# A change to a kernel

A Trainium2 kernel in raw Bass. Each change is traced through the code before it is run; then its result is given, and at the end why.

## The kernel

This version passes the check below.

~~~python
import concourse.bass as bass
from concourse import mybir
from contextlib import ExitStack
def dlrm_tower(nc, ids, picked_ids, dense, tables, w1_pairs, w1_dense, b1, w2, b2, w3, out):
    fp32 = mybir.dt.float32
    fp32r = mybir.dt.float32r
    int32 = mybir.dt.int32
    ALU = mybir.AluOpType
    ACT = mybir.ActivationFunctionType
    P = 128
    BATCH = out.shape[1]
    TILES = BATCH // P
    D = dense.shape[1]
    NT = len(tables)
    NF = NT + 1
    QUAD = 4
    NS = picked_ids.shape[0]
    TS = TILES - picked_ids.shape[1] // P
    picked_tables = tables[NT - NS:]
    TROWS = 125
    CHUNKS = [tbl.shape[0] // TROWS for tbl in picked_tables]
    KMAX = max(CHUNKS)
    MADE = [n - 1 for n in CHUNKS]
    SLOTS = 12
    LOADS = 3
    PARTS = 3
    SHIFTS = NF // 2
    PITCH = NF + SHIFTS
    KI = 9
    KP = NF // KI
    H1, H2 = w1_dense.shape[1], w2.shape[1]
    M1, M2 = H1 // P, H2 // P
    BLK = 32
    QUADRANTS = P // BLK
    def quads(t):
        n = NF if t < TS else NF - NS
        return [range(f, min(f + QUAD, n)) for f in range(0, n, QUAD)]
    STEPS = {
        (0, "start"): [("select", 0)],
        (0, 1): [("select", 1)],
        (0, 2): [("select", 2)],
        (0, 3): [("select", 3)],
        (0, 4): [("select", 4)],
        (0, 5): [("select", 5)],
        (0, 6): [("select", 6)],
        (0, "gram"): [("select", 7), ("pairs", 0), ("dense", 0)],
        (1, 0): [("layer1", 0), ("select", 8)],
        (1, 4): [("layer2", 0)],
        (2, 0): [("layer3", 0)],
        (2, 1): [("pairs", 1), ("dense", 1)],
        (2, 2): [("layer1", 1)],
        (2, 4): [("layer2", 1)],
        (3, 0): [("layer3", 1)],
        (3, 1): [("pairs", 2), ("dense", 2)],
        (3, 2): [("layer1", 2)],
        (3, 3): [("layer2", 2)],
        (3, "gram"): [("dense", 3), ("warm", 7), ("pairs", 3), ("layer3", 2), ("layer1", 3), ("layer2", 3), ("layer3", 3)],
    }
    def steps_after(t, q):
        return STEPS.get((t, q), [])
    RING = 3
    turn = {}
    for t, q in [(0, "start")] + [(t, q) for t in range(TILES) for q in [*range(len(quads(t))), "mid", "gram"]]:
        if q in range(len(quads(t))):
            turn["quad", t, q] = len(turn)
        for step in steps_after(t, q):
            if step[0] in ("select", "layer3"):
                turn[step] = len(turn)
    ctx = ExitStack()
    with ctx:
        def sb(name, shape, dt=fp32):
            return ctx.enter_context(nc.sbuf_tensor(name, shape, dt))
        def ps(name, shape):
            return ctx.enter_context(nc.psum_tensor(name, shape, fp32))
        def sem(name):
            return ctx.enter_context(nc.semaphore(name))
        ids_sb = sb("ids_sb", [P, TILES, NT], mybir.dt.int32)
        dense_sb = sb("dense_sb", [P, TILES, D])
        emb = [sb(f"emb{t}", [P, quads(t)[-1][-1], D]) for t in range(TILES)]
        identity = sb("identity", [P, P])
        feat_t = sb("feat_t", [P, TILES, P * NF + BLK - NF])
        feat_v = feat_t[:, :, 0:P * NF].rearrange("p t (b f) -> p t b f", f=NF)
        pairs = sb("pairs", [P, BLK * PITCH])
        packed = sb("packed", [P, 2, NF * SHIFTS])
        pairs_t = sb("pairs_t", [KI * SHIFTS, KP, P])
        h1_t = sb("h1_t", [P, M1, P])
        h2_t = sb("h2_t", [P, TILES, M2, P])
        ids_all = sb("ids_all", [P, LOADS, (TILES - TS) * P], int32)
        row_int = [sb(f"row_int{k}", [TROWS, k], int32) for k in sorted(set(CHUNKS))]
        row_of = {k: sb(f"row_of{k}", [TROWS, k]) for k in sorted(set(CHUNKS))}
        table_raw = sb("table_raw", [TROWS, LOADS, KMAX * D])
        table_hi = sb("table_hi", [TROWS, PARTS, KMAX * D], fp32r)
        table_lo = sb("table_lo", [TROWS, PARTS, KMAX * D], fp32r)
        distance = sb("distance", [TROWS, 2, (TILES - TS) * P])
        last_hot = sb("last_hot", [TROWS, 2, (TILES - TS) * P], fp32r)
        one_hot = sb("one_hot", [TROWS, SLOTS, (TILES - TS) * P], fp32r)
        y_row = sb("y_row", [1, BATCH])
        w1p_sb = sb("w1p_sb", [KI * SHIFTS, KP, H1])
        w1d_sb = sb("w1d_sb", [P, H1])
        w2_sb = sb("w2_sb", [P, M1, H2])
        w3_sb = sb("w3_sb", [P, M2])
        b1_sb = sb("b1_sb", [P, M1])
        b2_sb = sb("b2_sb", [P, M2])
        ring = [ps(f"ring{i}", [P, QUAD, P]) for i in range(RING)]
        gram_ps = ps("gram_ps", [P, BLK, BLK])
        pairs_t_ps = ps("pairs_t_ps", [P, QUAD, P])
        mlp_ps = [ps(f"mlp_ps{i}", [P, QUAD, P]) for i in range(2)]
        h1_ps = [mlp_ps[m % 2][:, m // 2, :] for m in range(M1)]
        h2_ps = [mlp_ps[0][:, M1 // 2, :], pairs_t_ps[:, KP, :]]
        ids_in = sem("ids_in")
        dense_in = sem("dense_in")
        weights_in = sem("weights_in")
        identity_zero = sem("identity_zero")
        identity_ready = sem("identity_ready")
        tail_zero = sem("tail_zero")
        gathered = [[sem(f"gathered_{t}_{q}") for q in range(len(quads(t)))] for t in range(TILES)]
        ring_filled = sem("ring_filled")
        ring_copied = sem("ring_copied")
        rows_numbered = sem("rows_numbered")
        row_of_ready = sem("row_of_ready")
        ids_all_in = [sem(f"ids_all_in{i}") for i in range(LOADS)]
        table_in = [sem(f"table_in{i}") for i in range(LOADS)]
        hi_ready = sem("hi_ready")
        lo_ready = sem("lo_ready")
        one_hot_ready = sem("one_hot_ready")
        one_hot_used = sem("one_hot_used")
        ids_all_used = sem("ids_all_used")
        distance_ready = sem("distance_ready")
        last_hot_ready = sem("last_hot_ready")
        gram_ready = sem("gram_ready")
        pairs_ready = sem("pairs_ready")
        packed_ready = sem("packed_ready")
        pairs_transposed = sem("pairs_transposed")
        pairs_t_ready = sem("pairs_t_ready")
        h1_summed = sem("h1_summed")
        h1_ready = [sem("h1_ready_dve"), sem("h1_ready_act")]
        h2_summed = sem("h2_summed")
        h2_ready = [sem("h2_ready_dve"), sem("h2_ready_act")]
        y_out = sem("y_out")
        block = ctx.enter_context(nc.Block())
        @block.sync
        def _(sp):
            sp.dma_start(ids_sb[:], ids).then_inc(ids_in, 16)
            def load_table(s):
                if s >= LOADS:
                    sp.wait_ge(ids_all_used, s - LOADS + 1)
                    sp.wait_ge(last_hot_ready, s - LOADS + 1)
                sp.dma_start(ids_all[:, s % LOADS, :],
                             picked_ids[s:s + 1, :].to_broadcast([P, picked_ids.shape[1]])).then_inc(
                                 ids_all_in[s % LOADS], 16)
                n = CHUNKS[s]
                rows = picked_tables[s].rearrange("(p k) d -> p (k d)", k=n)
                for a, b in ((0, 112), (112, TROWS)):
                    sp.dma_start(table_raw[a:b, s % LOADS, 0:n * D], rows[a:b, :]).then_inc(
                        table_in[s % LOADS], 16)
            load_table(0)
            sp.dma_start(dense_sb[:], dense.rearrange("(t p) d -> p t d", p=P)).then_inc(dense_in, 16)
            for s in range(1, NS):
                load_table(s)
                if s == LOADS + 2:
                    for dst, src in ((w1p_sb[:], w1_pairs), (w1d_sb[:], w1_dense),
                                     (w2_sb[:], w2.rearrange("(k p) n -> p k n", p=P)),
                                     (b1_sb[:], b1), (b2_sb[:], b2), (w3_sb[:], w3)):
                        sp.dma_start(dst, src).then_inc(weights_in, 16)
            sp.wait_ge(ring_copied, len(turn))
            sp.dma_start(out, y_row[:]).then_inc(y_out, 16)
            sp.wait_ge(y_out, 16)
        @block.gpsimd
        def _(pool):
            nc.gpsimd.memset(feat_t[:, :, P * NF:], 0.0).then_inc(tail_zero, 1)
            nc.gpsimd.memset(identity[:], 0.0).then_inc(identity_zero, 1)
            for rows in row_int:
                nc.gpsimd.iota(rows[:], pattern=[[1, rows.shape[1]]], base=0,
                               channel_multiplier=rows.shape[1]).then_inc(rows_numbered, 1)
            pool.wait_ge(identity_zero, 1)
            nc.gpsimd.affine_select(out=identity[:], in_=identity[:], compare_op=ALU.not_equal, fill=1.0,
                                    base=0, pattern=[[-1, P]], channel_multiplier=1).then_inc(identity_ready, 1)
            pool.wait_ge(ids_in, 16)
            for t in range(TILES):
                for q, features in enumerate(quads(t)):
                    for f in features:
                        if f > 0:
                            pool.indirect_dma_start(
                                emb[t][:, f - 1, :], None, tables[f - 1],
                                bass.IndirectOffsetOnAxis(ap=ids_sb[:, t, f - 1:f], axis=0),
                            ).then_inc(gathered[t][q], 16)
        @block.vector
        def _(dve):
            def make_one_hot(s):
                n, before = CHUNKS[s], sum(MADE[:s])
                dve.wait_ge(ids_all_in[s % LOADS], 16 * (s // LOADS + 1))
                for k in range(MADE[s]):
                    if k == (n - 2 if s == 0 else 2):
                        dve.wait_ge(hi_ready, s + 1)
                        nc.vector.tensor_tensor(table_lo[:, s % PARTS, 0:n * D], table_raw[:, s % LOADS, 0:n * D],
                                                table_hi[:, s % PARTS, 0:n * D].bitcast(fp32),
                                                ALU.subtract).then_inc(lo_ready, 1)
                    c = before + k
                    if c >= SLOTS:
                        dve.wait_ge(one_hot_used, c - SLOTS + 1)
                    last = nc.vector.tensor_scalar(one_hot[:, c % SLOTS, :], ids_all[0:TROWS, s % LOADS, :],
                                                   row_of[n][:, k:k + 1], None, ALU.is_equal)
                    last.then_inc(one_hot_ready, 1)
                dve.wait_ge(one_hot_ready, before + MADE[s])
                dve.wait_ge(lo_ready, s + 1)
                dve.sem_inc(ids_all_used, 1)
            def layer1(t):
                if t == 0:
                    dve.wait_ge(weights_in, 96)
                dve.wait_ge(h1_summed, 2 * t + 1)
                for m in range(0, M1, 2):
                    nc.vector.tensor_scalar(h1_t[:, m, :], h1_ps[m], b1_sb[:, m:m + 1], 0.0,
                                            ALU.add, ALU.max).then_inc(h1_ready[0], 1)
            def layer2(t):
                dve.wait_ge(h2_summed, M2 * t + 1)
                nc.vector.tensor_scalar(h2_t[:, t, 0, :], h2_ps[0], b2_sb[:, 0:1], 0.0,
                                        ALU.add, ALU.max).then_inc(h2_ready[0], 1)
            def take_steps(t, q):
                for step, i in steps_after(t, q):
                    if step == "select" and i + 1 < NS:
                        make_one_hot(i + 1)
                    if step == "layer1":
                        layer1(i)
                    if step == "layer2":
                        layer2(i)
            dve.wait_ge(rows_numbered, len(row_int))
            for rows in row_int:
                last = nc.vector.tensor_copy(row_of[rows.shape[1]][:], rows[:])
                last.then_inc(row_of_ready, 1)
            dve.wait_ge(row_of_ready, len(row_int))
            make_one_hot(0)
            take_steps(0, "start")
            for t in range(TILES):
                for q in range(len(quads(t))):
                    take_steps(t, q)
                take_steps(t, "mid")
                dve.wait_ge(gram_ready, t + 1)
                if t >= 1:
                    dve.wait_ge(packed_ready, t)
                by_j = gram_ps[:].rearrange("p g j -> p j g")
                to_j = pairs[:].rearrange("p (i j) -> p j i", j=PITCH)
                nc.vector.transpose(to_j[:, 1:NF, :], by_j[:, 1:NF, :])
                nc.vector.transpose(to_j[:, NF:PITCH, :], by_j[:, 0:SHIFTS, :]).then_inc(pairs_ready, 1)
                dve.wait_ge(pairs_ready, t + 1)
                if t >= 2:
                    dve.wait_ge(pairs_transposed, t - 1)
                rows = pairs[:, 1:1 + NF * (PITCH + 1)].rearrange("p (i s) -> p i s", i=NF)
                nc.vector.tensor_copy(packed[:, t % 2, :].rearrange("p (i s) -> p i s", i=NF),
                                      rows[:, :, 0:SHIFTS]).then_inc(packed_ready, 1)
                take_steps(t, "gram")
        @block.scalar
        def _(act):
            def round_table(s):
                act.wait_ge(table_in[s % LOADS], 32 * (s // LOADS + 1))
                if s >= PARTS:
                    act.wait_ge(ring_filled, turn["select", s - PARTS] + 1)
                nc.scalar.copy(table_hi[:, s % PARTS, 0:CHUNKS[s] * D],
                               table_raw[:, s % LOADS, 0:CHUNKS[s] * D]).then_inc(hi_ready, 1)
            def make_last_hot(s):
                k = CHUNKS[s] - 1
                act.wait_ge(ids_all_in[s % LOADS], 16 * (s // LOADS + 1))
                if s >= 2:
                    act.wait_ge(last_hot_ready, s - 1)
                nc.scalar.activation(distance[:, s % 2, :], ids_all[0:TROWS, s % LOADS, :], ACT.Square,
                                     bias=row_of[CHUNKS[s]][:, k:k + 1], scale=-1.0).then_inc(distance_ready, 1)
                act.wait_ge(distance_ready, s + 1)
                nc.scalar.activation(last_hot[:, s % 2, :], distance[:, s % 2, :], ACT.Relu,
                                     bias=1.0, scale=-1.0).then_inc(last_hot_ready, 1)
            def copy_selected(s):
                n = turn["select", s]
                act.wait_ge(ring_filled, n + 1)
                nc.scalar.copy(feat_v[:, TS:TILES, :, NF - NS + s],
                               ring[n % RING][:, 0:TILES - TS, :]).then_inc(ring_copied, 1)
            def copy_pairs(t):
                act.wait_ge(pairs_transposed, t + 1)
                nc.scalar.copy(pairs_t[:], pairs_t_ps[0:KI * SHIFTS, 0:KP, :]).then_inc(pairs_t_ready, 1)
            def layer1(t):
                if t == 0:
                    act.wait_ge(weights_in, 96)
                act.wait_ge(h1_summed, 2 * t + 2)
                for m in range(1, M1, 2):
                    nc.scalar.activation(h1_t[:, m, :], h1_ps[m], ACT.Relu,
                                         bias=b1_sb[:, m:m + 1]).then_inc(h1_ready[1], 1)
            def layer2(t):
                act.wait_ge(h2_summed, M2 * t + 2)
                nc.scalar.activation(h2_t[:, t, 1, :], h2_ps[1], ACT.Relu,
                                     bias=b2_sb[:, 1:2]).then_inc(h2_ready[1], 1)
            def layer3(t):
                n = turn["layer3", t]
                act.wait_ge(ring_filled, n + 1)
                nc.scalar.copy(y_row[:, t * P:(t + 1) * P], ring[n % RING][0:1, 0, :]).then_inc(ring_copied, 1)
            def take_steps(t, q):
                for step, i in steps_after(t, q):
                    if step == "select":
                        if i + 1 < NS:
                            make_last_hot(i + 1)
                        copy_selected(i)
                        if i + PARTS < NS:
                            round_table(i + PARTS)
                    if step == "pairs":
                        copy_pairs(i)
                    if step == "layer1":
                        layer1(i)
                    if step == "layer2":
                        layer2(i)
                    if step == "layer3":
                        layer3(i)
            act.wait_ge(row_of_ready, len(row_int))
            make_last_hot(0)
            for s in range(min(PARTS, NS)):
                round_table(s)
            take_steps(0, "start")
            for t in range(TILES):
                for q, features in enumerate(quads(t)):
                    n = turn["quad", t, q]
                    act.wait_ge(ring_filled, n + 1)
                    nc.scalar.copy(feat_v[:, t, :, features[0]:features[-1] + 1].rearrange("p b f -> p f b"),
                                   ring[n % RING][:, 0:len(features), :]).then_inc(ring_copied, 1)
                    take_steps(t, q)
                take_steps(t, "mid")
                take_steps(t, "gram")
        @block.tensor
        def _(pe):
            def ring_free(n):
                if n >= RING:
                    pe.wait_ge(ring_copied, n - RING + 1)
            def select(s):
                n, before = turn["select", s], sum(MADE[:s])
                ring_free(n)
                for k in range(CHUNKS[s]):
                    c = before + k
                    if k < MADE[s]:
                        pe.wait_ge(one_hot_ready, c + 1)
                        rows = one_hot[:, c % SLOTS, :]
                    else:
                        pe.wait_ge(last_hot_ready, s + 1)
                        rows = last_hot[:, s % 2, :]
                    if k == 0:
                        pe.wait_ge(hi_ready, s + 1)
                        pe.wait_ge(lo_ready, s + 1)
                    for part in (table_hi, table_lo):
                        last = nc.tensor.matmul(ring[n % RING][:, 0:TILES - TS, :],
                                                part[:, s % PARTS, k * D:(k + 1) * D], rows,
                                                start=(k == 0 and part is table_hi),
                                                stop=(k == CHUNKS[s] - 1 and part is table_lo))
                    last.then_inc(one_hot_used if k < MADE[s] else ring_filled, 1)
            def layer1_sum(m, weights, inputs, first=False, last=False):
                return nc.tensor.matmul(h1_ps[m], weights[:, m * P:(m + 1) * P], inputs,
                                        start=first and m < 2, stop=last, skip_group_check=True)
            BY_BANK = [*range(0, M1, 2), *range(1, M1, 2)]
            def transpose_pairs(t):
                pe.wait_ge(packed_ready, t + 1)
                if t >= 1:
                    pe.wait_ge(h2_ready[1], t)
                for k in range(KP):
                    last = nc.tensor.transpose(pairs_t_ps[0:KI * SHIFTS, k, :],
                                               packed[:, t % 2, KI * SHIFTS * k:KI * SHIFTS * (k + 1)],
                                               identity[:])
                last.then_inc(pairs_transposed, 1)
            def dense_part(t):
                if t == 0:
                    pe.wait_ge(weights_in, 96)
                for m in BY_BANK:
                    if t >= 1 and m < 2:
                        pe.wait_ge([h2_ready[0], h1_ready[1]][m], [t, (M1 // 2) * t][m])
                    layer1_sum(m, w1d_sb, feat_v[:, t, :, 0], first=True)
            def layer1(t):
                pe.wait_ge(pairs_t_ready, t + 1)
                for m in BY_BANK:
                    for k in range(KP):
                        last = layer1_sum(m, w1p_sb[:, k, :], pairs_t[:, k, :], last=(k == KP - 1))
                    if m >= M1 - 2:
                        last.then_inc(h1_summed, 1)
            def layer2(t):
                for half in range(2):
                    for m in range(M2):
                        for k in range(half, M1, 2):
                            if m == 0:
                                pe.wait_ge(h1_ready[half], (M1 // 2) * t + k // 2 + 1)
                            if m == 0 and k == 0:
                                pe.wait_ge(h1_ready[0], (M1 // 2) * (t + 1))
                            last = nc.tensor.matmul(h2_ps[m], w2_sb[:, k, m * P:(m + 1) * P], h1_t[:, k, :],
                                                    start=(k == 0), stop=(k == M1 - 1))
                        if half == 1:
                            last.then_inc(h2_summed, 1)
            def layer3(t):
                n = turn["layer3", t]
                ring_free(n)
                for k in range(M2):
                    pe.wait_ge(h2_ready[k], t + 1)
                    last = nc.tensor.matmul(ring[n % RING][0:1, 0, :], w3_sb[:, k:k + 1], h2_t[:, t, k, :],
                                            start=(k == 0), stop=(k == M2 - 1))
                last.then_inc(ring_filled, 1)
            def warm(count):
                n = turn["layer3", TILES - 2]
                ring_free(n)
                for _ in range(count):
                    nc.tensor.matmul(ring[n % RING][:, 0, :], identity[:], identity[:], start=True, stop=True)
            def take_steps(t, q):
                for step, i in steps_after(t, q):
                    {"select": select, "pairs": transpose_pairs, "dense": dense_part, "layer1": layer1,
                     "layer2": layer2, "layer3": layer3, "warm": warm}[step](i)
            take_steps(0, "start")
            pe.wait_ge(identity_ready, 1)
            pe.wait_ge(dense_in, 16)
            pe.wait_ge(tail_zero, 1)
            for t in range(TILES):
                for q, features in enumerate(quads(t)):
                    n = turn["quad", t, q]
                    pe.wait_ge(gathered[t][q], 16 * sum(1 for f in features if f > 0))
                    ring_free(n)
                    for k, f in enumerate(features):
                        rows = emb[t][:, f - 1, :] if f > 0 else dense_sb[:, t, :]
                        last = nc.tensor.transpose(ring[n % RING][:, k, :], rows, identity[:])
                    last.then_inc(ring_filled, 1)
                    take_steps(t, q)
                gathered_last = turn["quad", t, len(quads(t)) - 1]
                pe.wait_ge(ring_copied, 1 + (gathered_last if t < TS else max(gathered_last, turn.get(("select", NS - 1), 0))))
                if t >= 1:
                    pe.wait_ge(pairs_ready, t)
                for g in range(BLK):
                    if g == BLK // 2:
                        take_steps(t, "mid")
                    for c in range(QUADRANTS):
                        at = (BLK * c + g) * NF
                        last = nc.tensor.matmul(gram_ps[BLK * c:BLK * (c + 1), g, 0:NF],
                                                feat_t[:, t, at:at + BLK], feat_t[:, t, at:at + NF],
                                                start=True, stop=True)
                last.then_inc(gram_ready, 1)
                take_steps(t, "gram")
_TABLES = 26
_FEATURES = _TABLES + 1
_P = 128
_SELECTED = (6, 7, 9, 14, 16, 17, 18, 1, 5)
_SELECTED_FROM = 1
_ORDER = tuple(f for f in range(_TABLES) if f not in _SELECTED) + _SELECTED
def _pair_rows():
    import numpy as _np
    row = {}
    for a in range(_FEATURES):
        for b in range(a + 1, _FEATURES):
            row[a, b] = len(row)
    feature = (0,) + tuple(f + 1 for f in _ORDER)
    rows = []
    for i in range(_FEATURES):
        for s in range(1, _FEATURES // 2 + 1):
            rows.append(row[tuple(sorted((feature[i], feature[(i + s) % _FEATURES])))])
    return _np.array(rows)
def kernel(**inputs):
    import numpy as _np
    import concourse.bacc as _bacc
    from concourse import mybir as _mybir
    from concourse.bass_utils import run_bass_kernel_spmd as _run
    ids = _np.asarray(inputs["ids"])[:, list(_ORDER)]
    w1 = _np.asarray(inputs["W_top1"])
    batch = ids.shape[0]
    rows = _pair_rows()
    laid_out = {
        "ids": ids.reshape(batch // _P, _P, _TABLES).transpose(1, 0, 2),
        "picked_ids": ids[_SELECTED_FROM * _P:, _TABLES - len(_SELECTED):].T,
        "dense": _np.asarray(inputs["r_dense_features"]),
        "w1_pairs": w1[rows].reshape(3, len(rows) // 3, -1).transpose(1, 0, 2),
        "w1_dense": w1[len(rows):],
        "b1": _np.asarray(inputs["b_top1"]).reshape(-1, _P).T,
        "w2": _np.asarray(inputs["W_top2"]),
        "b2": _np.asarray(inputs["b_top2"]).reshape(-1, _P).T,
        "w3": _np.asarray(inputs["W_top3"]).reshape(-1, _P).T,
    }
    for f in range(_TABLES):
        laid_out[f"tbl_{f}"] = _np.asarray(inputs[f"tbl_{f}"])
    nc = _bacc.Bacc("TRN2", target_bir_lowering=False, num_devices=1)
    arrays, aps = {}, {}
    for name, a in laid_out.items():
        a = _np.ascontiguousarray(a)
        arrays[f"in_{name}_dram"] = a
        aps[name] = nc.dram_tensor(f"in_{name}_dram", a.shape, _mybir.dt.from_np(a.dtype),
                                   kind="ExternalInput").ap()
    out = nc.dram_tensor("out_dram", (1, batch), _mybir.dt.float32, kind="ExternalOutput").ap()
    dlrm_tower(nc, aps["ids"], aps["picked_ids"], aps["dense"], [aps[f"tbl_{f}"] for f in _ORDER],
               aps["w1_pairs"], aps["w1_dense"], aps["b1"], aps["w2"], aps["b2"], aps["w3"], out)
    r = _run(nc, [arrays], core_ids=[0])
    return r.results[0]["out_dram"].reshape(batch, 1)
~~~

## The check

Each version is built for the chip and then run in the instruction-level simulator with its race detector on. The run must end, and the outputs must be finite and agree with the reference within bounds. A version can fail by a data race, a semaphore race, a deadlock, NaN or inf, wrong values, a read of memory that it has not written, or a refusal by the build. The simulator fills memory that was never written with NaN and refuses most reads of bytes that still belong to an earlier tile.

## Change 1, to the kernel above

~~~diff
--- before.py
+++ after.py
@@ -42,23 +42,23 @@
         (0, 3): [("select", 3)],
         (0, 4): [("select", 4)],
         (0, 5): [("select", 5)],
-        (0, 6): [("select", 6)],
-        (0, "gram"): [("select", 7), ("pairs", 0), ("dense", 0)],
-        (1, 0): [("layer1", 0), ("select", 8)],
-        (1, 4): [("layer2", 0)],
-        (2, 0): [("layer3", 0)],
+        (0, "gram"): [("select", 6), ("pairs", 0), ("dense", 0), ("select", 7), ("layer1", 0)],
+        (1, 1): [("select", 8)],
+        (1, 2): [("layer2", 0), ("select", 9)],
+        (1, 4): [("layer3", 0)],
         (2, 1): [("pairs", 1), ("dense", 1)],
         (2, 2): [("layer1", 1)],
         (2, 4): [("layer2", 1)],
         (3, 0): [("layer3", 1)],
         (3, 1): [("pairs", 2), ("dense", 2)],
         (3, 2): [("layer1", 2)],
-        (3, 3): [("layer2", 2)],
-        (3, "gram"): [("dense", 3), ("warm", 7), ("pairs", 3), ("layer3", 2), ("layer1", 3), ("layer2", 3), ("layer3", 3)],
+        (3, 3): [("layer2", 2), ("dense", 3)],
+        (3, "gram"): [("warm", 9), ("pairs", 3), ("layer3", 2), ("layer1", 3), ("layer2", 3), ("layer3", 3)],
     }
     def steps_after(t, q):
         return STEPS.get((t, q), [])
     RING = 3
+    WARM_START = 20
     turn = {}
     for t, q in [(0, "start")] + [(t, q) for t in range(TILES) for q in [*range(len(quads(t))), "mid", "gram"]]:
         if q in range(len(quads(t))):
@@ -391,17 +391,20 @@
                     last = nc.tensor.matmul(ring[n % RING][0:1, 0, :], w3_sb[:, k:k + 1], h2_t[:, t, k, :],
                                             start=(k == 0), stop=(k == M2 - 1))
                 last.then_inc(ring_filled, 1)
-            def warm(count):
-                n = turn["layer3", TILES - 2]
+            def warm(count, n):
                 ring_free(n)
                 for _ in range(count):
                     nc.tensor.matmul(ring[n % RING][:, 0, :], identity[:], identity[:], start=True, stop=True)
             def take_steps(t, q):
                 for step, i in steps_after(t, q):
+                    if step == "warm":
+                        warm(i, turn["layer3", TILES - 2] if q == "gram" else turn["quad", t, q + 1])
+                        continue
                     {"select": select, "pairs": transpose_pairs, "dense": dense_part, "layer1": layer1,
-                     "layer2": layer2, "layer3": layer3, "warm": warm}[step](i)
+                     "layer2": layer2, "layer3": layer3}[step](i)
+            pe.wait_ge(identity_ready, 1)
+            warm(WARM_START, 0)
             take_steps(0, "start")
-            pe.wait_ge(identity_ready, 1)
             pe.wait_ge(dense_in, 16)
             pe.wait_ge(tail_zero, 1)
             for t in range(TILES):
@@ -431,7 +434,7 @@
 _TABLES = 26
 _FEATURES = _TABLES + 1
 _P = 128
-_SELECTED = (6, 7, 9, 14, 16, 17, 18, 1, 5)
+_SELECTED = (6, 7, 9, 14, 16, 17, 18, 1, 5, 11)
 _SELECTED_FROM = 1
 _ORDER = tuple(f for f in range(_TABLES) if f not in _SELECTED) + _SELECTED
 def _pair_rows():
~~~

### Trace

1. Hunks in the diff's order.
   - `STEPS`: select 6 moves from (0, 6) to (0, "gram"). layer1 0 moves to the end of (0, "gram"). select 8 moves to (1, 1). select 9 is new at (1, 2), beside layer2 0. layer3 0 moves to (1, 4). dense 3 moves to (3, 3). warm becomes 9. Touched: `turn`, the ring banks, `one_hot`, `last_hot`, `table_hi`, `table_lo` and the `mlp_ps` banks.
   - `WARM_START = 20`, and `warm(count, n)` takes its ring index.
   - `take_steps` on PE handles "warm". The `identity_ready` wait moves ahead of a new `warm(WARM_START, 0)` into `ring[0]`.
   - `_SELECTED` gains table 11, so NS = 10: `picked_ids`, `_ORDER`, `quads`, `emb` and `CHUNKS` change.

2. Shapes. STEPS covers t = 0..3, so TILES = 4. `picked_ids` is [10, 384], so TS = 1. quads(0) has 7 entries. For t >= 1, n = 17 gives 5 quads, the last being [16]. The keys (1, 4), (2, 4) and (3, 3) all exist. `emb[t]` for t >= 1 has 16 rows, and f - 1 reaches 15. `copy_selected` writes features 17..26 for s = 0..9, and the quads write 0..16: no gap and no overlap. `_pair_rows` and the table list both follow `_ORDER`, so the host layout agrees.

3. Turns: sel0 0, quads (0,0) and (0,1) 1 and 2, sel1 3, (0,2) 4, sel2 5, (0,3) 6, sel3 7, (0,4) 8, sel4 9, (0,5) 10, sel5 11, (0,6) 12, sel6 13, sel7 14, (1,0) 15, (1,1) 16, sel8 17, (1,2) 18, sel9 19, (1,3) 20, (1,4) 21, layer3 0 22, tile 2 quads 23..27, (3,0) 28, layer3 1 29, (3,1) to (3,4) 30..33, layer3 2 34, layer3 3 35. Total 36. ACT and PE walk the same list, so `ring_copied` and `ring_filled` count alike; `warm` increments neither.

4. Does the start warm collide with anything? `ring_free(0)` waits for nothing, and ring[0] has no earlier user. The matmuls have start and stop set, and select(0) follows on PE with start=True. The Trainium skill's tensor page says matmuls start and complete in program order. ACT reads ring[0] only after `ring_filled` 1, from select(0). Identity is complete through `identity_ready`. Pool reaches that increment without any wait on PE. Closed.

5. The end warm takes n = 34 by the "gram" branch. `ring_free(34)` needs `ring_copied` >= 32, and the gram of tile 3 already waited for 34. Slot 1 was last used by n = 31. layer3(2) follows on the same engine with start=True.

6. Can the order at (0, "gram") deadlock? PE's gram of tile 0 waits for `ring_copied` 13, which needs ACT only as far as quad (0,6). ACT at (0, 5) does `make_last_hot(6)`, `copy_selected(5)`, `round_table(8)`. Load 8 needs `ids_all_used` >= 6 and `last_hot_ready` >= 6, which one-hot 5 and last-hot 5 gave at (0, 4). DVE at (0, 5) makes one_hot(6); if it needs slots that select 6 frees, PE still arrives, since gram 0 has no wait on DVE.

7. Then PE: select 6 has its one-hots from (0, 5), last_hot 6 from (0, 5) and hi 6 from step 3. DVE waits for `gram_ready` 1, gives `packed_ready` 1, then makes one_hot(7) under select 6. ACT does last_hot 7, copies 13, and `round_table(9)`: load 9 needs `ids_all_used` >= 7 and `last_hot_ready` >= 7, both given by table 6 at (0, 5). `ring_filled` >= 14 is select 6 itself. PE pairs 0 needs packed_ready 1, made before one_hot(7). ACT copy_pairs 0 follows. PE dense 0 needs the weights, queued after load 5. select 7 needs one_hot(7) and last_hot(7), both made in the select 6 step. PE layer1 0 needs `pairs_t_ready` 1, given before ACT's select 7 step. DVE makes one_hot(8), with hi 8 ready from step 5, then runs layer1. No cycle.

8. Tile 1. sel8, n = 17, needs `ring_copied` 15, which is sel7's copy. ACT makes last_hot(9) at (1, 1): `ids_all_in[0]` >= 64, the fourth load there. DVE makes one_hot(9) there with `hi_ready` >= 10, from round_table(9). At (1, 2) PE runs layer2 0, whose `h1_ready` values come from layer1 0 on both engines, then select 9. ACT's layer2 waits for `h2_summed` 2, which is issued before select 9, so it is not behind it. If one_hot(9) needs slots, PE reaches select 9 without DVE's layer2. Closed.

9. Reuse of buffers by table 9. `table_hi` slot 0 was used by table 6; `act.wait_ge(ring_filled, turn["select", s - PARTS] + 1)` orders it. `table_lo` slot 0 is written after `hi_ready` 10, which follows that wait. `last_hot` slot 1 was read by select 7, and `copy_selected(7)` waited for its `ring_filled` earlier. `distance` waits for `last_hot_ready` >= 8. `table_raw` slot 0 waits for `ids_all_used` 7, which includes lo 6.

10. Gram 1 waits for 1 + max(21, 19) = 22, covering select 9's copy. Layer3 0 at (1, 4), n = 22, needs `ring_copied` 20 and `h2_ready` 1, given at (1, 2). Pairs 1 at (2, 1) waits for h2_ready[1] >= 1. Closed.

11. dense 3 at (3, 3) is the riskiest read: `feat_v[:, t, :, 0]` of tile 3 before the gram wait. Who wrote it? Quad (3,0), n = 28, so `ring_copied` >= 29 is needed. Quad (3,3), n = 32, ran `ring_free(32)`, which waits for 30. Ordered. ACT may still be writing features 8..15 of the same tile, with the same stride of 27 elements but other columns, so no byte is shared. A coarse detector? Before the change, ACT's `copy_selected(0)` could interleave in address range with pool's unordered tail memset, and that version passed.

12. Do the banks of dense 3 allow it? m = 0 waits for `h2_ready[0]` >= 3, DVE's layer2(2), which depends only on PE's layer2(2) just issued. DVE's layer1(2) reads came earlier. m = 1 waits for `h1_ready[1]` >= 3 * M1/2. Until layer1(3), PE writes ring, `gram_ps` and `pairs_t_ps` only, so no start clears the bits of the mlp banks. The open partial sums survive.

13. Between dense 0 and layer1 0 now stands select 7, in a ring bank. The same argument closes it. `pairs_t` and `h1_t` keep their chains through `pairs_transposed` and `h1_summed`.

14. Table 11's row count is not printed. It must be a multiple of 125 with at least 4 chunks, since `k == 2` triggers lo. Space, taking D = 128, H1 = 512, H2 = 256: the other buffers come to about 155,500 bytes. The hi, lo and raw tables take 4,608 bytes per chunk of KMAX, so KMAX up to 12 fits about 208 KiB. `emb` shrinks by 1,536 bytes. This size remains the one unseen item.

15. Every new wait is satisfiable and every moved access is ordered. The riskiest is dense 3's early read, closed by `pe.wait_ge(ring_copied, n - RING + 1)` with n = 32. The forecast is a pass, with table 11's size as the residual doubt.

Verdict before the run: it passes the check (chance of passing: 87 in 100).

### Result

The version passed the check.

## Why change 1 passed

A near version deadlocked:

~~~text
DeadlockException: Deadlock detected!
simulate(): machine quiescent with 29 timeline(s) still parked — deadlock:
  core 0 I-100: parked on SemWait { wait: SyncWait { sync_type: semaphore, id: 129, ant_name: Some("ring_copied"), wait_mode: sem_ge_imm, wait_value: Some(35), wait_reg: None }, receive_overhead_ns: 0 }
  core 0 I-1615: parked on SemWait { wait: SyncWait { sync_type: semaphore, id: 154, ant_name: Some("h2_ready_dve"), wait_mode: sem_ge_imm, wait_value: Some(3), wait_reg: None }, receive_overhead_ns: 29 }
[cut]
~~~

From that version to this one (the hunks that bear on the fault; 4 others are left out):

~~~diff
--- before.py
+++ after.py
@@ -54,10 +53,11 @@
         (3, 1): [("pairs", 2), ("dense", 2)],
         (3, 2): [("layer1", 2)],
-        (3, 3): [("dense", 3)],
-        (3, "gram"): [("layer2", 2), ("warm", 3), ("pairs", 3), ("layer3", 2), ("layer1", 3), ("layer2", 3), ("layer3", 3)],
+        (3, 3): [("layer2", 2), ("dense", 3)],
+        (3, "gram"): [("warm", 9), ("pairs", 3), ("layer3", 2), ("layer1", 3), ("layer2", 3), ("layer3", 3)],
     }
     def steps_after(t, q):
         return STEPS.get((t, q), [])
     RING = 3
+    WARM_START = 20
     turn = {}
     for t, q in [(0, "start")] + [(t, q) for t in range(TILES) for q in [*range(len(quads(t))), "mid", "gram"]]:
~~~

The easiest place to break is the order of two steps at (3, 3). `dense_part(3)` on PE, for m = 0, waits `pe.wait_ge([h2_ready[0], h1_ready[1]][m], [t, (M1 // 2) * t][m])`, that is `h2_ready_dve` >= 3. Only DVE's `layer2(2)` gives the third increment, after `dve.wait_ge(h2_summed, M2 * t + 1)`, and PE's own `layer2(2)` raises `h2_summed`. This version has `(3, 3): [("layer2", 2), ("dense", 3)]`, so PE issues the sum before it waits.

The near version had `(3, 3): [("dense", 3)]` and `("layer2", 2)` only in (3, "gram"). PE waited for a result whose input it had still to compute. The message shows that wait: I-1615 on `h2_ready_dve`, value 3. I-100, on `ring_copied` 35, is likely SP's final wait. Its select count is not printed; 9 selects, 22 quads and 4 layer3 turns would make 35, so SP would be a victim.

The rule comes from the code. The wait cannot be dropped: `h2_ps[0]` shares `mlp_ps[0]` with `h1_ps[0]`. By the Trainium skill's PSUM page, a first matmul clears the written-bits of its whole bank on the quadrants it writes, so `layer2(2)` after `dense_part(3)` would lose the open sums in `mlp_ps[0]` (not run). Here nothing starts a group in the mlp banks between `dense_part(3)` and `layer1(3)`.

On a chip. No chip run of this version is shown, and a pass in the simulator leaves that open.

The trace in hindsight. The forecast was right. Step 12 decided it: the third `h2_ready[0]` depends on PE's `layer2(2)`, issued just before, and no start reaches the mlp banks before `layer1(3)`. Step 11 is false in "ACT may still be writing features 8..15". PE's `layer2(2)` has already waited for `h1_ready[1]` of tile 2, which ACT raises after its copy of quad (3, 2), and that queue is strict FIFO. So among the tile's quads only (3, 3), features 12..15, can still be in flight. Step 11 also calls the tail memset unordered against `copy_selected(0)`. Pool issues that memset before the `iota` instructions, and `rows_numbered` leads through `row_of_ready` to every ACT copy, so with Pool's FIFO queue the memset comes first and the comparison proves nothing about a coarse detector. The finding of step 11 stands, because no byte is shared. The turn numbers, the total of 36 and the space sum recount correctly. Step 14 rested on the unprinted row count of table 11 and on assumed widths; the pass settles that they fit and give enough chunks.

To carry over. When a step that opens an accumulation early is moved in a static schedule, list each semaphore it waits on and check that the same engine has already issued the work that leads to the increment. Then check that no later start hits that bank before the sum closes.
